# A change to a kernel

A Trainium2 kernel in Tile. Each change is traced through the code before it is run; then its result is given, and at the end why.

## The inputs

The reference program's inputs, by name, type and shape:

~~~text
x: float32 [16, 128, 512]
ctx_2048: float32 [16, 128, 512]
L0_xattn_Wq: float32 [128, 128]
L0_xattn_bq: float32 [128]
L0_xattn_Wk: float32 [128, 128]
L0_xattn_bk: float32 [128]
L0_xattn_Wv: float32 [128, 128]
L0_xattn_bv: float32 [128]
L0_xattn_Wo: float32 [128, 128]
L0_xattn_bo: float32 [128]
L0_ffn_gate_w: float32 [32, 512]
L0_ffn_w_gate_proj: float32 [32, 192, 512]
L0_ffn_w_up_proj: float32 [32, 192, 512]
L0_ffn_w_down_proj: float32 [32, 512, 192]
~~~

## The kernel

This version passes the check below.

~~~python
from contextlib import ExitStack
import numpy as np
import concourse.bass as bass
import concourse.tile as tile
from concourse import mybir
from concourse.masks import make_identity
from concourse._compat import with_exitstack
F32 = mybir.dt.float32
I32 = mybir.dt.int32
AF = mybir.ActivationFunctionType
ALU = mybir.AluOpType
AX = mybir.AxisListType
PSUM = bass.MemoryType.PSUM
P = 128
B, C, T = 16, 128, 512
HEADS, HD = 8, 16
NG, HPG = 2, 4
SLOT = 32
NT = T // P
E, I, TOPK = 32, 192, 8
IR = I - P
NK = T // P
GB = 4
NGRP = B // GB
CAP = 576
HALF = CAP // 2
NB = CAP // 32
NM = -(-CAP // P)
NSLOT = E * CAP
ZROWS = 9
FAR = float(1 << 20)
EPS = 1e-5
VW = HPG * (P + HD)
LOWEST = -3.0e38
@with_exitstack
def kernel_body(
    ctx: ExitStack,
    tc: tile.TileContext,
    x: bass.AP,
    c: bass.AP,
    wqk: bass.AP,
    bqk: bass.AP,
    wvo: bass.AP,
    bv: bass.AP,
    bo: bass.AP,
    rope: bass.AP,
    gate: bass.AP,
    route_c: bass.AP,
    wgu: bass.AP,
    wd: bass.AP,
    out: bass.AP,
):
    nc = tc.nc
    const = ctx.enter_context(tc.tile_pool(name="const", bufs=1))
    wpool = ctx.enter_context(tc.tile_pool(name="weights", bufs=3))
    dram = ctx.enter_context(tc.tile_pool(name="dram", bufs=1, space=bass.MemoryType.DRAM))
    xall = dram.tile([B * P, T], F32, tag="xall", name="xall")
    xslot = dram.tile([NSLOT, T], F32, tag="xslot", name="xslot")
    yslot = dram.tile([NSLOT, T], F32, tag="yslot", name="yslot")
    xs = [const.tile([P, T], F32, tag=f"x{b}", name=f"x{b}") for b in range(B)]
    slots = [const.tile([P, TOPK], I32, tag=f"slot{b}", name=f"slot{b}") for b in range(B)]
    w8 = [const.tile([P, TOPK], F32, tag=f"w8_{b}", name=f"w8_{b}") for b in range(B)]
    wover = const.tile([P, B, E], F32, tag="wover", name="wover")
    taken = [const.tile([P, E], F32, tag=f"taken{i}", name=f"taken{i}") for i in range(2)]
    nc.vector.memset(taken[0], 0.0)
    ident = const.tile([P, P], F32, tag="ident", name="ident")
    make_identity(nc, ident)
    eps = const.tile([P, 1], F32, tag="eps", name="eps")
    nc.vector.memset(eps, EPS)
    for b in range(GB):
        nc.sync.dma_start(xs[b], x[b])
    wqk_sb = const.tile([P, 2, 2, NG, P], F32, tag="wqk", name="wqk_sb")
    nc.sync.dma_start(wqk_sb, wqk)
    bqk_sb = const.tile([P, 2, 2, NG], F32, tag="bqk", name="bqk_sb")
    nc.sync.dma_start(bqk_sb, bqk)
    rope_sb = const.tile([P, 2, T], F32, tag="rope", name="rope_sb")
    nc.sync.dma_start(rope_sb, rope)
    wvo_sb = const.tile([P, 2, C], F32, tag="wvo", name="wvo_sb")
    nc.sync.dma_start(wvo_sb, wvo)
    bv_sb = const.tile([P, NT, C], F32, tag="bv", name="bv_sb")
    nc.sync.dma_start(bv_sb, bv)
    bo_sb = const.tile([P, 1], F32, tag="bo", name="bo_sb")
    nc.sync.dma_start(bo_sb, bo)
    gate_sb = const.tile([P, NK, E], F32, tag="gate", name="gate_sb")
    route_sb = const.tile([P, 2 * P + E], F32, tag="route", name="route_sb")
    def load_expert(e, name):
        wgu_sb = wpool.tile([P, NK, 2 * I], F32, tag="wgu", name=f"wgu{name}")
        wd_sb = wpool.tile([P, 2, T], F32, tag="wd", name=f"wd{name}")
        nc.sync.dma_start(wgu_sb, wgu[e])
        nc.sync.dma_start(wd_sb, wd[e])
        return wgu_sb, wd_sb
    with ExitStack() as actx:
        keep = actx.enter_context(tc.tile_pool(name="keep", bufs=1))
        io = actx.enter_context(tc.tile_pool(name="io", bufs=2))
        qk = actx.enter_context(tc.tile_pool(name="qk", bufs=2))
        pp = actx.enter_context(tc.tile_pool(name="pp", bufs=3))
        small = actx.enter_context(tc.tile_pool(name="small", bufs=4))
        ps_s = actx.enter_context(tc.tile_pool(name="ps_s", bufs=2, space=PSUM))
        ps_m = actx.enter_context(tc.tile_pool(name="ps_m", bufs=4, space=PSUM))
        vpads = []
        for i in range(2):
            vp = keep.tile([P, NT, NG, VW], F32, tag=f"vpad{i}", name=f"vpad{i}")
            nc.gpsimd.memset(vp, 0.0)
            for sc in range(NT):
                nc.gpsimd.memset(
                    vp[:, sc].rearrange("p g (j w) -> p g j w", w=P + HD)[:, :, :, 64 : 64 + HD], 1.0
                )
            vpads.append(vp)
        zeros = keep.tile([P, ZROWS * T], F32, tag="zeros", name="zeros")
        nc.gpsimd.memset(zeros, 0.0)
        for r in range(0, NSLOT, P * ZROWS):
            nc.scalar.dma_start(
                xslot[r : r + P * ZROWS, :].rearrange("(p r) t -> p (r t)", r=ZROWS), zeros
            )
        maxes = []
        for i in range(2):
            mc = keep.tile([P, NT, HPG, SLOT], F32, tag=f"maxes{i}", name=f"maxes{i}")
            nc.gpsimd.memset(mc, 0.0)
            maxes.append(mc)
        def norm_stats(grp, which):
            mv = small.tile([P, GB, 2], F32, tag=f"mv{which}", name=f"mv{which}_{grp}", bufs=2)
            for i in range(GB):
                st = small.tile([P, 6], F32, tag="bnst", name=f"st{which}_{grp}_{i}")
                nc.vector.bn_stats(st, xs[grp * GB + i])
                nc.vector.bn_aggr(mv[:, i, :], st)
            std = small.tile([P, GB], F32, tag="std", name=f"std{which}_{grp}", bufs=2)
            nc.scalar.activation(std, mv[:, :, 1], AF.Sqrt, bias=eps, scale=1.0)
            rstd = small.tile([P, GB], F32, tag=f"rstd{which}", name=f"rstd{which}_{grp}", bufs=2)
            nc.vector.reciprocal(rstd, std)
            return mv, rstd
        def normed(b, stats, which):
            mv, rstd = stats
            i = b % GB
            xn = io.tile([P, T], F32, tag="xn", name=f"xn{which}_{b}")
            nc.vector.tensor_scalar(
                xn, xs[b], mv[:, i, 0:1], rstd[:, i : i + 1], ALU.subtract, ALU.mult
            )
            return xn
        def values(b, cb):
            ps = ps_m.tile([P, T], F32, tag="m", name=f"psv_{b}")
            for sc in range(NT):
                nc.tensor.matmul(
                    ps[:, sc * C : (sc + 1) * C],
                    cb[:, sc * P : (sc + 1) * P],
                    wvo_sb[:, 0, :],
                    start=True,
                    stop=True,
                )
            v3 = ps.rearrange("p (s g j w) -> p s g j w", s=NT, g=NG, j=HPG)
            b3 = bv_sb.rearrange("p s (g j w) -> p s g j w", g=NG, j=HPG)
            for g in range(NG):
                nc.vector.tensor_tensor(
                    vpads[b % 2][:, :, g, :].rearrange("p s (j w) -> p s j w", w=P + HD)[:, :, :, 0:HD],
                    v3[:, :, g],
                    b3[:, :, g],
                    ALU.add,
                )
        def project(b, g, side, src):
            parts = []
            for var in range(2):
                ps = ps_m.tile([P, T], F32, tag="m", name=f"psp_{b}_{g}_{side}_{var}")
                nc.tensor.matmul(ps, wqk_sb[:, side, var, g, :], src, start=True, stop=True)
                t = qk.tile([P, T], F32, tag=f"part{var}", name=f"part_{b}_{g}_{side}_{var}")
                nc.vector.scalar_tensor_tensor(
                    t, ps, bqk_sb[:, side, var, g : g + 1], rope_sb[:, var, :], ALU.add, ALU.mult
                )
                parts.append(t)
            r = qk.tile([P, T], F32, tag=f"qk{side}", name=f"qk_{b}_{g}_{side}")
            nc.gpsimd.tensor_tensor(r, parts[0], parts[1], ALU.add)
            return r
        def unit_maxes(b, g, q, k):
            mc = maxes[g]
            for tt in range(NT):
                for jp in range(HPG // 2):
                    s = ps_s.tile([P, 2, T], F32, tag="s", name=f"s1_{b}_{g}_{tt}_{jp}")
                    for i in range(2):
                        rows = slice((2 * jp + i) * SLOT, (2 * jp + i + 1) * SLOT)
                        nc.tensor.matmul(
                            s[:, i, :], q[rows, tt * P : (tt + 1) * P], k[rows, :], start=True, stop=True
                        )
                    nc.vector.tensor_reduce(mc[:, tt, 2 * jp : 2 * jp + 2, HD], s, AX.X, ALU.max)
                    yield
            ps = ps_m.tile([P, T], F32, tag="m", name=f"psmx_{b}_{g}")
            for tt in range(NT):
                nc.tensor.transpose(
                    ps[:, tt * P : (tt + 1) * P], mc[:, tt].rearrange("p j w -> p (j w)"), ident
                )
            qa = qk.tile([P, T], F32, tag="qa", name=f"qa_{b}_{g}")
            nc.vector.tensor_tensor(qa, q, ps, ALU.subtract)
            return qa
        def unit_attend(b, g, qa, k, oT):
            av = ps_m.tile([P, T], F32, tag="m", name=f"av_{b}_{g}")
            pend = None
            def weigh(sc, jp, pr):
                for i in range(2):
                    j = 2 * jp + i
                    nc.tensor.matmul(
                        av,
                        vpads[b % 2][:, sc, g, j * P : (j + 1) * P],
                        pr[:, i, :],
                        start=(sc == 0 and jp == 1 and i == 0),
                        stop=(sc == NT - 1 and jp == 0 and i == 1),
                    )
            for sc in range(NT):
                for jp in reversed(range(HPG // 2)):
                    s = ps_s.tile([P, 2, T], F32, tag="s", name=f"s2_{b}_{g}_{sc}_{jp}")
                    for i in range(2):
                        rows = slice((2 * jp + i) * SLOT, (2 * jp + i + 1) * SLOT)
                        nc.tensor.matmul(
                            s[:, i, :], k[rows, sc * P : (sc + 1) * P], qa[rows, :], start=True, stop=True
                        )
                    pr = pp.tile([P, 2, T], F32, tag="p", name=f"p_{b}_{g}_{sc}_{jp}")
                    nc.scalar.activation(pr, s, AF.Exp, scale=HD**-0.5)
                    if pend is not None:
                        weigh(*pend)
                    pend = (sc, jp, pr)
                    yield
            weigh(*pend)
            r = io.tile([64, T], F32, tag="rden", name=f"rden_{b}_{g}")
            nc.vector.reciprocal(r, av[64:128, :])
            nc.vector.tensor_tensor(oT[g * 64 : (g + 1) * 64, :], av[0:64, :], r, ALU.mult)
        def project_out(b, oT):
            ps = ps_m.tile([P, T], F32, tag="m", name=f"pso_{b}")
            nc.tensor.matmul(ps, wvo_sb[:, 1, :], oT, start=True, stop=True)
            nc.vector.scalar_tensor_tensor(xs[b], ps, bo_sb[:, 0:1], xs[b], ALU.add, ALU.add)
        def route(b, stats):
            xn = normed(b, stats, 2)
            nc.sync.dma_start(xall[b * P : (b + 1) * P, :], xn)
            ps = ps_m.tile([P, T], F32, tag="m", name=f"pst_{b}")
            for kk in range(NK):
                nc.tensor.transpose(
                    ps[:, kk * P : (kk + 1) * P], xn[:, kk * P : (kk + 1) * P], ident
                )
            xt = io.tile([P, NK, P], F32, tag="xt", name=f"xt_{b}")
            nc.scalar.copy(xt, ps.rearrange("p (k t) -> p k t", k=NK))
            pl = ps_m.tile([P, T], F32, tag="m", name=f"psl_{b}")
            for kk in range(NK):
                nc.tensor.matmul(
                    pl[:, 0:E], xt[:, kk, :], gate_sb[:, kk, :], start=(kk == 0), stop=(kk == NK - 1)
                )
            lg = small.tile([P, E], F32, tag="lg", name=f"lg_{b}")
            nc.vector.tensor_copy(lg, pl[:, 0:E])
            top = small.tile([P, TOPK], F32, tag="top", name=f"top_{b}")
            nc.vector.max(top, lg)
            rest = small.tile([P, E], F32, tag="rest", name=f"rest_{b}")
            nc.vector.match_replace(rest, top, lg, LOWEST)
            chosen = small.tile([P, E], F32, tag="chosen", name=f"chosen_{b}")
            nc.vector.tensor_tensor(chosen, lg, rest, ALU.not_equal)
            pr = ps_m.tile([P, T], F32, tag="m", name=f"psr_{b}")
            nc.tensor.matmul(pr[:, 0:E], route_sb[:, 0:P], chosen, start=True, stop=False)
            nc.tensor.matmul(pr[:, 0:E], route_sb[:, P : 2 * P], taken[b % 2], start=False, stop=True)
            nc.vector.tensor_tensor(taken[(b + 1) % 2], taken[b % 2], chosen, ALU.add)
            fits = small.tile([P, E], F32, tag="fits", name=f"fits_{b}")
            nc.vector.scalar_tensor_tensor(fits, pr[:, 0:E], float(CAP), chosen, ALU.is_lt, ALU.mult)
            key = small.tile([P, E], F32, tag="key", name=f"key_{b}")
            nc.vector.tensor_tensor(key, pr[:, 0:E], route_sb[:, 2 * P : 2 * P + E], ALU.add)
            nc.vector.tensor_tensor(key, key, fits, ALU.mult)
            key8 = small.tile([P, TOPK], F32, tag="key8", name=f"key8_{b}")
            nc.vector.max(key8, key)
            far = small.tile([P, TOPK], F32, tag="far", name=f"far_{b}")
            nc.vector.tensor_scalar(far, key8, 0.0, FAR, ALU.is_equal, ALU.mult)
            nc.vector.scalar_tensor_tensor(slots[b], key8, -1.0, far, ALU.add, ALU.add)
            for k in range(TOPK):
                put = nc.gpsimd.indirect_dma_start(
                    out=xslot,
                    out_offset=bass.IndirectOffsetOnAxis(ap=slots[b][:, k : k + 1], axis=0),
                    in_=xn,
                    in_offset=None,
                    bounds_check=NSLOT - 1,
                    oob_is_err=False,
                )
                tc.declare_no_dep(put.ins, group="puts", reason="no slot is given twice")
                tc.add_to_no_dep_group("puts", put.ins)
            ntop = small.tile([P, 1], F32, tag="ntop", name=f"ntop_{b}")
            nc.vector.tensor_scalar_mul(ntop, top[:, 0:1], -1.0)
            ex = small.tile([P, E], F32, tag="ex", name=f"ex_{b}")
            nc.scalar.activation(ex, lg, AF.Exp, bias=ntop, scale=1.0)
            num = small.tile([P, E], F32, tag="num", name=f"num_{b}")
            nc.vector.tensor_tensor(num, ex, chosen, ALU.mult)
            den = small.tile([P, 1], F32, tag="den", name=f"den_{b}")
            nc.vector.tensor_reduce(den, num, AX.X, ALU.add)
            rden = small.tile([P, 1], F32, tag="rd", name=f"rd_{b}")
            nc.vector.reciprocal(rden, den)
            w = small.tile([P, E], F32, tag="w", name=f"w_{b}")
            nc.vector.tensor_scalar_mul(w, num, rden)
            wf = small.tile([P, E], F32, tag="wf", name=f"wf_{b}")
            nc.vector.tensor_tensor(wf, w, fits, ALU.mult)
            nc.vector.tensor_tensor(wover[:, b, :], w, wf, ALU.subtract)
            same = small.tile([P, TOPK, E], F32, tag="same", name=f"same_{b}", bufs=2)
            nc.vector.tensor_tensor(
                same,
                key.unsqueeze(1).to_broadcast([P, TOPK, E]),
                key8.unsqueeze(2).to_broadcast([P, TOPK, E]),
                ALU.is_equal,
            )
            nc.vector.tensor_tensor(same, same, wf.unsqueeze(1).to_broadcast([P, TOPK, E]), ALU.mult)
            nc.vector.tensor_reduce(w8[b], same, AX.X, ALU.add)
        stats1 = norm_stats(0, 1)
        pend = None
        oTs = {}
        def finish(unit):
            b, g, qa, k = unit
            if g == 0:
                oTs[b] = io.tile([P, T], F32, tag="oT", name=f"oT_{b}")
            yield from unit_attend(b, g, qa, k, oTs[b])
            if g == NG - 1:
                project_out(b, oTs.pop(b))
                if b % GB == GB - 1:
                    grp = b // GB
                    stats2 = norm_stats(grp, 2)
                    for bb in range(grp * GB, (grp + 1) * GB):
                        route(bb, stats2)
        for b in range(B):
            if b == 0:
                nc.sync.dma_start(gate_sb, gate)
                nc.sync.dma_start(route_sb, route_c)
            cb = io.tile([P, T], F32, tag="ctx", name=f"ctx_{b}", bufs=3)
            nc.sync.dma_start(cb, c[b])
            if b + GB < B:
                nc.sync.dma_start(xs[b + GB], x[b + GB])
            if b == GB - 1:
                ready = [load_expert(e, e) for e in range(3)]
            if b % GB == 0 and b:
                stats1 = norm_stats(b // GB, 1)
            xn = normed(b, stats1, 1)
            values(b, cb)
            for g in range(NG):
                q = project(b, g, 0, xn)
                k = project(b, g, 1, cb)
                last = finish(pend) if pend is not None else iter(())
                ahead = unit_maxes(b, g, q, k)
                while True:
                    try:
                        next(ahead)
                    except StopIteration as done:
                        pend = (b, g, done.value, k)
                        break
                    next(last, None)
                for _ in last:
                    pass
        for _ in finish(pend):
            pass
    xp = ctx.enter_context(tc.tile_pool(name="xp", bufs=2))
    hp = ctx.enter_context(tc.tile_pool(name="h", bufs=2))
    sp = ctx.enter_context(tc.tile_pool(name="silu", bufs=3))
    gp = ctx.enter_context(tc.tile_pool(name="gather", bufs=8))
    ps_u = ctx.enter_context(tc.tile_pool(name="ps_u", bufs=2, space=PSUM))
    ps_o = ctx.enter_context(tc.tile_pool(name="ps_o", bufs=2, space=PSUM))
    pf = ps_o.tile([P, T], F32, tag="y", name="ps_count")
    nc.tensor.matmul(pf[:, 0:E], route_sb[:, P : 2 * P], taken[B % 2], start=True, stop=True)
    most = const.tile([P, 1], F32, tag="most", name="most")
    nc.vector.tensor_reduce(most, pf[:, 0:E], AX.X, ALU.max)
    over = const.tile([P, 1], I32, tag="over", name="over")
    nc.vector.tensor_scalar(over, most, float(CAP), None, ALU.is_gt)
    def turned(rows, n, name):
        xg = xp.tile([P, CAP // 32, P], F32, tag="xg", name=f"xg{name}")
        xt = xp.tile([P, NK, CAP], F32, tag="xt", name=f"xt{name}")
        for a in range(4):
            nc.sync.dma_start(
                xg[32 * a : 32 * (a + 1), 0 : n // 32, :],
                rows[:, a * P : (a + 1) * P].rearrange("(b j) q -> j b q", j=32),
            )
        nc.vector.transpose(
            xt[:, :, 0:n].rearrange("p c (b j) -> p b c j", j=32),
            xg[:, 0 : n // 32, :].rearrange("p b (c i) -> p b c i", i=32),
        )
        return xt
    def expert(w, xt, n, name, emit):
        wgu_sb, wd_sb = w
        half = n // 2
        h1 = hp.tile([P, CAP], F32, tag="h1", name=f"h1_{name}")
        h2 = hp.tile([P, CAP], F32, tag="h2", name=f"h2_{name}")
        for hf in range(2):
            cols = slice(hf * half, (hf + 1) * half)
            ps = []
            for ch in range(3):
                p = ps_u.tile([P, T], F32, tag=f"u{ch}", name=f"psu_{name}_{hf}_{ch}")
                for kk in range(NK):
                    nc.tensor.matmul(
                        p[:, 0:half],
                        wgu_sb[:, kk, ch * P : (ch + 1) * P],
                        xt[:, kk, cols],
                        start=(kk == 0),
                        stop=(kk == NK - 1),
                    )
                ps.append(p)
            s1 = sp.tile([P, HALF], F32, tag="s1", name=f"s1_{name}_{hf}")
            nc.scalar.activation(s1[:, 0:half], ps[0][:, 0:half], AF.Silu)
            nc.vector.tensor_tensor(h1[:, cols], ps[1][:, 0:half], s1[:, 0:half], ALU.mult)
            s2 = sp.tile([P, HALF], F32, tag="s2", name=f"s2_{name}_{hf}")
            nc.scalar.activation(s2[IR:P, 0:half], ps[2][0:IR, 0:half], AF.Silu)
            lo = hf * half
            while lo < (hf + 1) * half:
                hi = min((lo // P + 1) * P, (hf + 1) * half)
                to = IR * (lo // P % 2)
                at = slice(lo - hf * half, hi - hf * half)
                nc.vector.tensor_tensor(
                    h2[to : to + IR, lo:hi], ps[2][IR:P, at], s2[IR:P, at], ALU.mult
                )
                lo = hi
        for m0 in range(0, -(-n // P), 2):
            ys = []
            for m in range(m0, min(m0 + 2, -(-n // P))):
                k = min(P, n - m * P)
                y = ps_o.tile([P, T], F32, tag="y", name=f"psy_{name}_{m}")
                nc.tensor.matmul(
                    y[0:k, :], h1[:, m * P : m * P + k], wd_sb[:, 0, :], start=True, stop=False
                )
                ys.append((m, k, y))
            for m, k, y in ys:
                to = IR * (m % 2)
                nc.tensor.matmul(
                    y[0:k, :],
                    h2[to : to + IR, m * P : m * P + k],
                    wd_sb[to : to + IR, 1, :],
                    start=False,
                    stop=True,
                )
            for m, k, y in ys:
                emit(m, k, y)
    for e in range(E):
        w = ready[e] if e < 3 else load_expert(e, e)
        xt = turned(xslot[e * CAP : (e + 1) * CAP, :], CAP, f"_{e}")
        yb = hp.tile([P, NM, T], F32, tag="yb", name=f"yb_{e}")
        def keep_rows(m, k, y):
            if m % 2:
                nc.vector.tensor_copy(yb[0:k, m, :], y[0:k, :])
            else:
                nc.scalar.copy(yb[0:k, m, :], y[0:k, :])
        expert(w, xt, CAP, f"{e}", keep_rows)
        full = CAP // P
        to = yslot[e * CAP : e * CAP + full * P, :].rearrange("(m p) t -> p m t", p=P)
        nc.sync.dma_start(to, yb[:, 0:full, :])
        if CAP % P:
            nc.sync.dma_start(
                yslot[e * CAP + full * P : (e + 1) * CAP, :], yb[0 : CAP % P, full, :]
            )
        if e >= E - TOPK:
            k = E - 1 - e
            for b in range(B):
                g = gp.tile([P, T], F32, tag="g", name=f"g_{k}_{b}")
                if k == TOPK - 1 and b < 8:
                    nc.gpsimd.memset(g, 0.0)
                nc.gpsimd.indirect_dma_start(
                    out=g,
                    out_offset=None,
                    in_=yslot[0 : (e + 1) * CAP, :],
                    in_offset=bass.IndirectOffsetOnAxis(ap=slots[b][:, k : k + 1], axis=0),
                    bounds_check=(e + 1) * CAP - 1,
                    oob_is_err=False,
                )
                nc.vector.scalar_tensor_tensor(
                    xs[b], g, w8[b][:, k : k + 1], xs[b], ALU.mult, ALU.add
                )
                if k == 0:
                    nc.sync.dma_start(out[b], xs[b])
    flag = nc.values_load(over[0:1, 0:1], min_val=0, max_val=1)
    with tc.If(flag > 0):
        with tc.For_i(0, E, 1) as e:
            w = load_expert(e, "_over")
            for grp in range(NGRP):
                n = GB * P
                xt = turned(xall[grp * n : (grp + 1) * n, :], n, f"_over{grp}")
                def add_rows(m, k, y):
                    b = grp * GB + m
                    nc.vector.scalar_tensor_tensor(
                        xs[b], y, wover[:, b, bass.ds(e, 1)], xs[b], ALU.mult, ALU.add
                    )
                expert(w, xt, n, f"over{grp}", add_rows)
        for b in range(B):
            nc.sync.dma_start(out[b], xs[b])
def _slots(w):
    w = np.asarray(w)
    heads = w.reshape((NG, HPG, HD) + w.shape[1:])
    swapped = np.concatenate([heads[:, :, HD // 2 :], heads[:, :, : HD // 2]], axis=2)
    r = np.zeros((2, NG, HPG, SLOT) + w.shape[1:], w.dtype)
    r[0, :, :, :HD] = heads
    r[1, :, :, :HD] = swapped
    return r.reshape((2, NG, P) + w.shape[1:])
def _rope():
    f32 = np.float32
    inv = f32(1.0) / np.power(f32(10000.0), np.arange(0, HD, 2, dtype=f32) / f32(HD))
    f = np.arange(T, dtype=f32)[None, :] * inv.astype(f32)[:, None]
    r = np.zeros((HPG, SLOT, 2, T), f32)
    half = HD // 2
    r[:, :half, 0] = r[:, half:HD, 0] = np.cos(f)
    r[:, :half, 1] = -np.sin(f)
    r[:, half:HD, 1] = np.sin(f)
    r[:, HD, 0] = 1.0
    return r.reshape(P, 2, T)
def kernel(**inputs):
    import concourse.bacc as _bacc
    from concourse.bass_utils import run_bass_kernel_spmd as _run
    a = {k: np.asarray(v) for k, v in inputs.items()}
    wqk = np.stack([_slots(a["L0_xattn_Wq"]), _slots(a["L0_xattn_Wk"])])
    bqk = np.stack([_slots(a["L0_xattn_bq"]), _slots(a["L0_xattn_bk"])])
    bqk.reshape(2, 2, NG, HPG, SLOT)[1, 0, :, :, HD] = 1.0
    gate, up = (
        a[f"L0_ffn_w_{n}_proj"].transpose(0, 2, 1).reshape(E, 4, NK, 32, I).transpose(0, 1, 3, 2, 4)
        for n in ("gate", "up")
    )
    wgu = np.concatenate([gate[..., :P], up[..., :P], gate[..., P:], up[..., P:]], axis=-1)
    wd = a["L0_ffn_w_down_proj"].transpose(0, 2, 1)
    route = np.concatenate(
        [
            np.triu(np.ones((P, P), np.float32), 1),
            np.ones((P, P), np.float32),
            np.broadcast_to(np.arange(E, dtype=np.float32) * CAP + 1, (P, E)),
        ],
        axis=1,
    )
    arrays = {
        "x": a["x"],
        "c": a["ctx_2048"],
        "wqk": wqk.transpose(4, 0, 1, 2, 3),
        "bqk": bqk.transpose(3, 0, 1, 2),
        "wvo": np.stack([a["L0_xattn_Wv"], a["L0_xattn_Wo"]]).transpose(2, 0, 1),
        "bv": np.broadcast_to(a["L0_xattn_bv"], (P, NT, C)),
        "bo": a["L0_xattn_bo"].reshape(C, 1),
        "rope": _rope(),
        "gate": a["L0_ffn_gate_w"].reshape(E, NK, P).transpose(2, 1, 0),
        "route": route,
        "wgu": wgu.reshape(E, P, NK, 2 * I),
        "wd": np.stack([wd[:, :P], np.concatenate([wd[:, P:], wd[:, P:]], axis=1)], axis=2),
    }
    nc = _bacc.Bacc("TRN2", target_bir_lowering=False, num_devices=1)
    sent, args = {}, []
    for name, v in arrays.items():
        sent[f"in_{name}_dram"] = v = np.ascontiguousarray(v)
        args.append(
            nc.dram_tensor(f"in_{name}_dram", v.shape, mybir.dt.from_np(v.dtype), kind="ExternalInput").ap()
        )
    args.append(nc.dram_tensor("out_dram", (B, C, T), F32, kind="ExternalOutput").ap())
    with tile.TileContext(nc) as tc:
        kernel_body(tc, *args)
    r = _run(nc, [sent], core_ids=[0])
    return r.results[0]["out_dram"]
~~~

## The check

Each version is built for the chip and then run in the instruction-level simulator with its race detector on. The run must end, and the outputs must be finite and agree with the reference within bounds. A version can fail by a data race, a semaphore race, a deadlock, NaN or inf, wrong values, a read of memory that it has not written, or a refusal by the build. The simulator fills memory that was never written with NaN and refuses most reads of bytes that still belong to an earlier tile. Tile gives a tile its slot at its first write; tiles of one tag take their slots in the order in which the code first writes them, while other ready work may be reordered; a deadlock over slots is found when the kernel is built.

## Change 1, to the kernel above

~~~diff
--- before.py
+++ after.py
@@ -28,7 +28,10 @@
 NM = -(-CAP // P)
 NSLOT = E * CAP
 ZROWS = 9
+ROW = 560
+WCOL, NCOL = T, T + E
 FAR = float(1 << 20)
+NOUT = B * P + CAP
 EPS = 1e-5
 VW = HPG * (P + HD)
 LOWEST = -3.0e38
@@ -46,6 +49,7 @@
     rope: bass.AP,
     gate: bass.AP,
     route_c: bass.AP,
+    number: bass.AP,
     wgu: bass.AP,
     wd: bass.AP,
     out: bass.AP,
@@ -55,11 +59,8 @@
     wpool = ctx.enter_context(tc.tile_pool(name="weights", bufs=3))
     dram = ctx.enter_context(tc.tile_pool(name="dram", bufs=1, space=bass.MemoryType.DRAM))
     xall = dram.tile([B * P, T], F32, tag="xall", name="xall")
-    xslot = dram.tile([NSLOT, T], F32, tag="xslot", name="xslot")
-    yslot = dram.tile([NSLOT, T], F32, tag="yslot", name="yslot")
+    xslot = dram.tile([NSLOT, ROW], F32, tag="xslot", name="xslot")
     xs = [const.tile([P, T], F32, tag=f"x{b}", name=f"x{b}") for b in range(B)]
-    slots = [const.tile([P, TOPK], I32, tag=f"slot{b}", name=f"slot{b}") for b in range(B)]
-    w8 = [const.tile([P, TOPK], F32, tag=f"w8_{b}", name=f"w8_{b}") for b in range(B)]
     wover = const.tile([P, B, E], F32, tag="wover", name="wover")
     taken = [const.tile([P, E], F32, tag=f"taken{i}", name=f"taken{i}") for i in range(2)]
     nc.vector.memset(taken[0], 0.0)
@@ -83,6 +84,7 @@
     nc.sync.dma_start(bo_sb, bo)
     gate_sb = const.tile([P, NK, E], F32, tag="gate", name="gate_sb")
     route_sb = const.tile([P, 2 * P + E], F32, tag="route", name="route_sb")
+    number_sb = const.tile([P, B + ZROWS], F32, tag="number", name="number_sb")
     def load_expert(e, name):
         wgu_sb = wpool.tile([P, NK, 2 * I], F32, tag="wgu", name=f"wgu{name}")
         wd_sb = wpool.tile([P, 2, T], F32, tag="wd", name=f"wd{name}")
@@ -106,12 +108,14 @@
                     vp[:, sc].rearrange("p g (j w) -> p g j w", w=P + HD)[:, :, :, 64 : 64 + HD], 1.0
                 )
             vpads.append(vp)
-        zeros = keep.tile([P, ZROWS * T], F32, tag="zeros", name="zeros")
-        nc.gpsimd.memset(zeros, 0.0)
-        for r in range(0, NSLOT, P * ZROWS):
-            nc.scalar.dma_start(
-                xslot[r : r + P * ZROWS, :].rearrange("(p r) t -> p (r t)", r=ZROWS), zeros
-            )
+        empty = keep.tile([P, ZROWS, ROW], F32, tag="empty", name="empty")
+        nc.gpsimd.memset(empty, 0.0)
+        def clear(part):
+            for r in range(part * 2 * P * ZROWS, (part + 1) * 2 * P * ZROWS, P * ZROWS):
+                nc.scalar.dma_start(
+                    xslot[r : r + P * ZROWS, :].rearrange("(p r) t -> p (r t)", r=ZROWS),
+                    empty.rearrange("p r t -> p (r t)"),
+                )
         maxes = []
         for i in range(2):
             mc = keep.tile([P, NT, HPG, SLOT], F32, tag=f"maxes{i}", name=f"maxes{i}")
@@ -131,9 +135,12 @@
         def normed(b, stats, which):
             mv, rstd = stats
             i = b % GB
-            xn = io.tile([P, T], F32, tag="xn", name=f"xn{which}_{b}")
+            if which == 2:
+                xn = io.tile([P, ROW], F32, tag="row", name=f"row_{b}", bufs=GB)
+            else:
+                xn = io.tile([P, T], F32, tag="xn", name=f"xn{which}_{b}")
             nc.vector.tensor_scalar(
-                xn, xs[b], mv[:, i, 0:1], rstd[:, i : i + 1], ALU.subtract, ALU.mult
+                xn[:, 0:T], xs[b], mv[:, i, 0:1], rstd[:, i : i + 1], ALU.subtract, ALU.mult
             )
             return xn
         def values(b, cb):
@@ -223,9 +230,10 @@
             ps = ps_m.tile([P, T], F32, tag="m", name=f"pso_{b}")
             nc.tensor.matmul(ps, wvo_sb[:, 1, :], oT, start=True, stop=True)
             nc.vector.scalar_tensor_tensor(xs[b], ps, bo_sb[:, 0:1], xs[b], ALU.add, ALU.add)
+            nc.sync.dma_start(out[b * P : (b + 1) * P, :], xs[b])
         def route(b, stats):
             xn = normed(b, stats, 2)
-            nc.sync.dma_start(xall[b * P : (b + 1) * P, :], xn)
+            nc.sync.dma_start(xall[b * P : (b + 1) * P, :], xn[:, 0:T])
             ps = ps_m.tile([P, T], F32, tag="m", name=f"pst_{b}")
             for kk in range(NK):
                 nc.tensor.transpose(
@@ -259,18 +267,8 @@
             nc.vector.max(key8, key)
             far = small.tile([P, TOPK], F32, tag="far", name=f"far_{b}")
             nc.vector.tensor_scalar(far, key8, 0.0, FAR, ALU.is_equal, ALU.mult)
-            nc.vector.scalar_tensor_tensor(slots[b], key8, -1.0, far, ALU.add, ALU.add)
-            for k in range(TOPK):
-                put = nc.gpsimd.indirect_dma_start(
-                    out=xslot,
-                    out_offset=bass.IndirectOffsetOnAxis(ap=slots[b][:, k : k + 1], axis=0),
-                    in_=xn,
-                    in_offset=None,
-                    bounds_check=NSLOT - 1,
-                    oob_is_err=False,
-                )
-                tc.declare_no_dep(put.ins, group="puts", reason="no slot is given twice")
-                tc.add_to_no_dep_group("puts", put.ins)
+            slot = small.tile([P, TOPK], I32, tag="slot", name=f"slot_{b}")
+            nc.vector.scalar_tensor_tensor(slot, key8, -1.0, far, ALU.add, ALU.add)
             ntop = small.tile([P, 1], F32, tag="ntop", name=f"ntop_{b}")
             nc.vector.tensor_scalar_mul(ntop, top[:, 0:1], -1.0)
             ex = small.tile([P, E], F32, tag="ex", name=f"ex_{b}")
@@ -281,20 +279,23 @@
             nc.vector.tensor_reduce(den, num, AX.X, ALU.add)
             rden = small.tile([P, 1], F32, tag="rd", name=f"rd_{b}")
             nc.vector.reciprocal(rden, den)
-            w = small.tile([P, E], F32, tag="w", name=f"w_{b}")
+            w = xn[:, WCOL : WCOL + E]
             nc.vector.tensor_scalar_mul(w, num, rden)
+            nc.vector.tensor_copy(xn[:, NCOL : NCOL + 1], number_sb[:, b : b + 1])
+            for k in range(TOPK):
+                put = nc.gpsimd.indirect_dma_start(
+                    out=xslot,
+                    out_offset=bass.IndirectOffsetOnAxis(ap=slot[:, k : k + 1], axis=0),
+                    in_=xn,
+                    in_offset=None,
+                    bounds_check=NSLOT - 1,
+                    oob_is_err=False,
+                )
+                tc.declare_no_dep(put.ins, group="puts", reason="no slot is given twice")
+                tc.add_to_no_dep_group("puts", put.ins)
             wf = small.tile([P, E], F32, tag="wf", name=f"wf_{b}")
             nc.vector.tensor_tensor(wf, w, fits, ALU.mult)
             nc.vector.tensor_tensor(wover[:, b, :], w, wf, ALU.subtract)
-            same = small.tile([P, TOPK, E], F32, tag="same", name=f"same_{b}", bufs=2)
-            nc.vector.tensor_tensor(
-                same,
-                key.unsqueeze(1).to_broadcast([P, TOPK, E]),
-                key8.unsqueeze(2).to_broadcast([P, TOPK, E]),
-                ALU.is_equal,
-            )
-            nc.vector.tensor_tensor(same, same, wf.unsqueeze(1).to_broadcast([P, TOPK, E]), ALU.mult)
-            nc.vector.tensor_reduce(w8[b], same, AX.X, ALU.add)
         stats1 = norm_stats(0, 1)
         pend = None
         oTs = {}
@@ -314,10 +315,15 @@
             if b == 0:
                 nc.sync.dma_start(gate_sb, gate)
                 nc.sync.dma_start(route_sb, route_c)
+                nc.sync.dma_start(number_sb, number)
+                nc.vector.tensor_copy(empty[:, :, NCOL], number_sb[:, B : B + ZROWS])
             cb = io.tile([P, T], F32, tag="ctx", name=f"ctx_{b}", bufs=3)
             nc.sync.dma_start(cb, c[b])
             if b + GB < B:
                 nc.sync.dma_start(xs[b + GB], x[b + GB])
+            if b == 1:
+                for part in range(8):
+                    clear(part)
             if b == GB - 1:
                 ready = [load_expert(e, e) for e in range(3)]
             if b % GB == 0 and b:
@@ -343,9 +349,8 @@
     xp = ctx.enter_context(tc.tile_pool(name="xp", bufs=2))
     hp = ctx.enter_context(tc.tile_pool(name="h", bufs=2))
     sp = ctx.enter_context(tc.tile_pool(name="silu", bufs=3))
-    gp = ctx.enter_context(tc.tile_pool(name="gather", bufs=8))
-    ps_u = ctx.enter_context(tc.tile_pool(name="ps_u", bufs=2, space=PSUM))
-    ps_o = ctx.enter_context(tc.tile_pool(name="ps_o", bufs=2, space=PSUM))
+    ps_u = ctx.enter_context(tc.tile_pool(name="ps_u", bufs=4, space=PSUM))
+    ps_o = ctx.enter_context(tc.tile_pool(name="ps_o", bufs=4, space=PSUM))
     pf = ps_o.tile([P, T], F32, tag="y", name="ps_count")
     nc.tensor.matmul(pf[:, 0:E], route_sb[:, P : 2 * P], taken[B % 2], start=True, stop=True)
     most = const.tile([P, 1], F32, tag="most", name="most")
@@ -365,8 +370,21 @@
             xg[:, 0 : n // 32, :].rearrange("p b (c i) -> p b c i", i=32),
         )
         return xt
-    def expert(w, xt, n, name, emit):
-        wgu_sb, wd_sb = w
+    def slot_notes(e):
+        full = CAP // P
+        notes = xp.tile([P, NM, E + 1], F32, tag="notes", name=f"notes_{e}")
+        rows = xslot[e * CAP : (e + 1) * CAP, WCOL : NCOL + 1]
+        nc.sync.dma_start(
+            notes[:, 0:full, :], rows[0 : full * P, :].rearrange("(m p) w -> p m w", p=P)
+        )
+        rest = CAP - full * P
+        nc.sync.dma_start(notes[0:rest, full, :], rows[full * P :, :])
+        to = xp.tile([P, NM], I32, tag="to", name=f"to_{e}")
+        nc.vector.tensor_copy(to[:, 0:full], notes[:, 0:full, E])
+        nc.vector.tensor_copy(to[0:rest, full : full + 1], notes[0:rest, full, E : E + 1])
+        return notes, to
+    def up(w, xt, n, name):
+        wgu_sb = w[0]
         half = n // 2
         h1 = hp.tile([P, CAP], F32, tag="h1", name=f"h1_{name}")
         h2 = hp.tile([P, CAP], F32, tag="h2", name=f"h2_{name}")
@@ -374,7 +392,7 @@
             cols = slice(hf * half, (hf + 1) * half)
             ps = []
             for ch in range(3):
-                p = ps_u.tile([P, T], F32, tag=f"u{ch}", name=f"psu_{name}_{hf}_{ch}")
+                p = ps_u.tile([P, T], F32, tag="u", name=f"psu_{name}_{hf}_{ch}")
                 for kk in range(NK):
                     nc.tensor.matmul(
                         p[:, 0:half],
@@ -398,6 +416,10 @@
                     h2[to : to + IR, lo:hi], ps[2][IR:P, at], s2[IR:P, at], ALU.mult
                 )
                 lo = hi
+        return h1, h2
+    def down(w, h, n, name, emit):
+        wd_sb = w[1]
+        h1, h2 = h
         for m0 in range(0, -(-n // P), 2):
             ys = []
             for m in range(m0, min(m0 + 2, -(-n // P))):
@@ -418,44 +440,42 @@
                 )
             for m, k, y in ys:
                 emit(m, k, y)
+    def settle(e, w, h, notes, to):
+        yb = hp.tile([P, NM, T], F32, tag="yb", name=f"yb_{e}")
+        def weighted(m, k, y):
+            if m % 2:
+                nc.vector.tensor_scalar_mul(yb[0:k, m, :], y[0:k, :], notes[0:k, m, e : e + 1])
+            else:
+                nc.scalar.activation(
+                    yb[0:k, m, :], y[0:k, :], AF.Copy, scale=notes[0:k, m, e : e + 1]
+                )
+            add = nc.gpsimd.indirect_dma_start(
+                out=out,
+                out_offset=bass.IndirectOffsetOnAxis(ap=to[0:k, m : m + 1], axis=0),
+                in_=yb[0:k, m, :],
+                in_offset=None,
+                compute_op=ALU.add,
+            )
+            tc.declare_no_dep(add.ins, group=f"adds{e}", reason="no row is in two slots of an expert")
+            tc.add_to_no_dep_group(f"adds{e}", add.ins)
+        down(w, h, CAP, f"{e}", weighted)
+    pend = None
+    ahead = turned(xslot[0:CAP, 0:T], CAP, "_0"), slot_notes(0)
     for e in range(E):
         w = ready[e] if e < 3 else load_expert(e, e)
-        xt = turned(xslot[e * CAP : (e + 1) * CAP, :], CAP, f"_{e}")
-        yb = hp.tile([P, NM, T], F32, tag="yb", name=f"yb_{e}")
-        def keep_rows(m, k, y):
-            if m % 2:
-                nc.vector.tensor_copy(yb[0:k, m, :], y[0:k, :])
-            else:
-                nc.scalar.copy(yb[0:k, m, :], y[0:k, :])
-        expert(w, xt, CAP, f"{e}", keep_rows)
-        full = CAP // P
-        to = yslot[e * CAP : e * CAP + full * P, :].rearrange("(m p) t -> p m t", p=P)
-        nc.sync.dma_start(to, yb[:, 0:full, :])
-        if CAP % P:
-            nc.sync.dma_start(
-                yslot[e * CAP + full * P : (e + 1) * CAP, :], yb[0 : CAP % P, full, :]
-            )
-        if e >= E - TOPK:
-            k = E - 1 - e
-            for b in range(B):
-                g = gp.tile([P, T], F32, tag="g", name=f"g_{k}_{b}")
-                if k == TOPK - 1 and b < 8:
-                    nc.gpsimd.memset(g, 0.0)
-                nc.gpsimd.indirect_dma_start(
-                    out=g,
-                    out_offset=None,
-                    in_=yslot[0 : (e + 1) * CAP, :],
-                    in_offset=bass.IndirectOffsetOnAxis(ap=slots[b][:, k : k + 1], axis=0),
-                    bounds_check=(e + 1) * CAP - 1,
-                    oob_is_err=False,
-                )
-                nc.vector.scalar_tensor_tensor(
-                    xs[b], g, w8[b][:, k : k + 1], xs[b], ALU.mult, ALU.add
-                )
-                if k == 0:
-                    nc.sync.dma_start(out[b], xs[b])
+        xt, notes = ahead
+        if e + 1 < E:
+            rows = xslot[(e + 1) * CAP : (e + 2) * CAP, 0:T]
+            ahead = turned(rows, CAP, f"_{e + 1}"), slot_notes(e + 1)
+        h = up(w, xt, CAP, f"{e}")
+        if pend is not None:
+            settle(*pend)
+        pend = (e, w, h, *notes)
+    settle(*pend)
     flag = nc.values_load(over[0:1, 0:1], min_val=0, max_val=1)
     with tc.If(flag > 0):
+        for b in range(B):
+            nc.vector.memset(xs[b], 0.0)
         with tc.For_i(0, E, 1) as e:
             w = load_expert(e, "_over")
             for grp in range(NGRP):
@@ -466,9 +486,9 @@
                     nc.vector.scalar_tensor_tensor(
                         xs[b], y, wover[:, b, bass.ds(e, 1)], xs[b], ALU.mult, ALU.add
                     )
-                expert(w, xt, n, f"over{grp}", add_rows)
+                down(w, up(w, xt, n, f"over{grp}"), n, f"over{grp}", add_rows)
         for b in range(B):
-            nc.sync.dma_start(out[b], xs[b])
+            nc.gpsimd.dma_start(out[b * P : (b + 1) * P, :], xs[b], accum_op=ALU.add)
 def _slots(w):
     w = np.asarray(w)
     heads = w.reshape((NG, HPG, HD) + w.shape[1:])
@@ -509,6 +529,13 @@
         ],
         axis=1,
     )
+    number = np.concatenate(
+        [
+            np.arange(B * P).reshape(B, P).T,
+            B * P + np.arange(P * ZROWS).reshape(P, ZROWS) % CAP,
+        ],
+        axis=1,
+    ).astype(np.float32)
     arrays = {
         "x": a["x"],
         "c": a["ctx_2048"],
@@ -520,6 +547,7 @@
         "rope": _rope(),
         "gate": a["L0_ffn_gate_w"].reshape(E, NK, P).transpose(2, 1, 0),
         "route": route,
+        "number": number,
         "wgu": wgu.reshape(E, P, NK, 2 * I),
         "wd": np.stack([wd[:, :P], np.concatenate([wd[:, P:], wd[:, P:]], axis=1)], axis=2),
     }
@@ -530,8 +558,8 @@
         args.append(
             nc.dram_tensor(f"in_{name}_dram", v.shape, mybir.dt.from_np(v.dtype), kind="ExternalInput").ap()
         )
-    args.append(nc.dram_tensor("out_dram", (B, C, T), F32, kind="ExternalOutput").ap())
+    args.append(nc.dram_tensor("out_dram", (NOUT, T), F32, kind="ExternalOutput").ap())
     with tile.TileContext(nc) as tc:
         kernel_body(tc, *args)
     r = _run(nc, [sent], core_ids=[0])
-    return r.results[0]["out_dram"]
+    return r.results[0]["out_dram"][: B * P].reshape(B, C, T)
~~~

### Trace

1. The diff, hunk by hunk.
 - Constants: `ROW = 560`, `WCOL, NCOL = T, T + E` (512, 544), `NOUT = B * P + CAP` (2624).
 - DRAM: `xslot` becomes [18432, 560] and `yslot` goes; the const tiles `slots` and `w8` go too.
 - New constant `number_sb` [128, 25].
 - `zeros` becomes `empty` [128, 9, 560], and `clear(part)` runs at b == 1.
 - `normed` with which == 2 takes tag `row`, bufs 4.
 - `project_out` stores `xs[b]` into `out`.
 - `route`: `slot` moves to pool `small`, `w` becomes a slice of `xn`, the puts move after it, and `same` goes.
 - Tail: PSUM tags `u` and `y` with 4 buffers each; `slot_notes`, `up`, `down` and `settle`; accumulating scatters into `out`; expert e-1 settles after `up(e)`.
 - Overflow branch: `xs` zeroed, then `accum_op=ALU.add`.
 - Host: `number`, and `out_dram` of 2624 rows, sliced on return.

2. Clearing `xslot`. Each DMA covers 128*9 = 1152 rows. Part 0 covers r = 0 and 1152, part 4 starts at 9216, and part 7 covers 16128 and 17280, ending at 18432 = NSLOT. `nc.gpsimd.memset(empty, 0.0)` writes every column, and the copy into `empty[:, :, NCOL]` takes 9 numbers per partition from columns 16..24. Its source DMA is traced just before it at b == 0. Row p*9+j gets 2048 + (p*9+j) % 576. Since 1152 = 2*576, each expert's 576 slots get 576 different numbers, 2048..2623. Clearing is traced at b == 1 and the first puts follow b == 3, so Tile orders them through `xslot`. This closes.

3. SBUF during attention, in bytes per partition.
 - const: xs 32768, wover 2048, taken 256, ident 512, wqk 4096, rope 4096, wvo 1024, bv 2048, gate 512, route 1152, number 128, small ones about 160: 48800.
 - weights: 3*(6144+4096) = 30720.
 - keep: 36864 + 20160 + 4096 = 61120.
 - io: xn 4096, ctx 6144, rden 4096, oT 4096, xt 4096, row 4*2240 = 8960: 31488.
 - qk 20480; pp 12288; small about 5440.
 The sum is about 210336 against about 208 KiB, the usable size that the Trainium skill's SBUF page gives. It fits by about 2.5 KB. In the expert phase the attention pools are gone, so that sum is smaller.

4. The row tile. Who writes its 560 columns? `normed` writes `xn[:, 0:T]`, columns 0..511. `nc.vector.tensor_scalar_mul(w, num, rden)` writes 512..543. `nc.vector.tensor_copy(xn[:, NCOL : NCOL + 1], number_sb[:, b : b + 1])` writes 544. Nothing writes 545..559: there is no memset of tag `row`. The put has `in_=xn`, the full [128, 560] tile, and its target is the full row of `xslot`. For row_0 (the first of four slots) the 15 trailing floats in each partition were never written. row_4 reuses that slot, and columns 545..559 are again unwritten. Does a later mask help? The consumer takes `WCOL : NCOL + 1`, columns 512..544, so the values are never used in arithmetic, but the DMA does read the bytes. `bounds_check=NSLOT - 1` drops whole rows only. The read is therefore real, on the first put of b == 0 in the first routed group. The zeros that `empty` put in those DRAM columns are overwritten by the unwritten bytes.

5. Scatter targets. `to` is the row number. A real slot carries b*128+p below 2048, from `np.arange(B * P).reshape(B, P).T`. `project_out` writes rows 0..2047 of `out`. Empty slots address 2048..2623. Which instruction writes these first? None: `project_out` covers 16*128 rows, and the overflow branch the same range. `compute_op=ALU.add` reads its destination, as the Trainium skill's DMA page says of accumulating DMAs. So an empty slot adds 0 to a row that the kernel never wrote. If that memory holds the simulator's NaN, the sum is NaN in a row that the host later slices off. This is a second unwritten read, later than step 4; it depends on the output buffer's initial contents and on an expert with fewer than 576 tokens. The mean load is 2048*8/32 = 512, so empty slots are expected.

6. Scatter ordering. That page warns about repeated destinations within one DMA and about accumulates in flight beside each other. Within expert e, every token has at most one slot and the empty numbers are distinct, so the group `adds{e}` has disjoint rows. Between experts the groups differ, so Tile keeps the edge through `out`. The overflow adds come after them through the same tensor. No lost add is found.

7. Three generations of `notes`. At trip e = 1, `slot_notes(2)` is traced before `settle(0)`, with bufs = 2 in `xp`. notes_2 waits for notes_0, whose last readers are in `settle(0)`. Those need h1_0, h2_0, w_0, yb_0 and `y` banks, none of which waits on notes_2. Ready work may pass a waiting first write, so `settle(0)` can go ahead. A middle trip e = 16 has the same form, and e = 31 traces no new notes. h1 and h2 hold two generations in two buffers. Weights at e = 3 need the slots of expert 0's: `wgu` is released by `up(0)` in trip 0, `wd` by `settle(0)` in trip 1. No cycle, though the overlap is reduced.

8. PSUM. `ps_u` 4 banks plus `ps_o` 4 banks is 8. `up` holds three `u` tiles at once and `down` two `y` tiles, so each fits its tag.

9. Operands. `notes[0:k, m, e : e + 1]` is a [k, 1] scale, legal for ScalarE and VectorE. The last chunk has k = 64 and `rest` = 64 rows of `notes` and `to`, both written. Empty rows have weight 0 and finite y, from zero inputs. In `weighted`, `e` is the argument of `settle`, so the delayed call uses the right column. With xs zeroed before the overflow loop, x is not counted twice.

10. Weighing. Routing, slot numbers, sums and space hold up. The fault met first is the put's read of columns 545..559, certain on every schedule; after it comes the add onto `out` rows 2048 and up. Both are reads of memory without a writer, though neither value reaches a returned row, so a simulator that lets DMAs carry such bytes would still show right results. The forecast is a refusal over unwritten memory.

Verdict before the run: it reads memory that it has not written, or goes out of bounds (chance of passing: 36 in 100).

### Result

The version read memory that it had not written, or went out of bounds.

~~~text
RuntimeError: Attempt to read data for sbuf tensor row_0_1324 (id: 217) accessed memory that's partially uninitialized
~~~

## Trying a fix

Step 4 found this fault: `row_0` in the message is the tile that the first put reads whole through `in_=xn`, columns 545..559 unwritten. A repair must write those columns before the puts; step 5's accumulated rows 2048..2623 of `out` lack a first write too.

~~~diff
--- before.py
+++ after.py
@@ -283,4 +283,5 @@
             nc.vector.tensor_scalar_mul(w, num, rden)
             nc.vector.tensor_copy(xn[:, NCOL : NCOL + 1], number_sb[:, b : b + 1])
+            nc.vector.memset(xn[:, NCOL + 1 : ROW], 0.0)
             for k in range(TOPK):
                 put = nc.gpsimd.indirect_dma_start(
@@ -325,4 +326,8 @@
                 for part in range(8):
                     clear(part)
+                nc.scalar.dma_start(
+                    out[B * P : NOUT, :].rearrange("(p r) t -> p r t", r=ZROWS),
+                    empty[0 : CAP // ZROWS, :, 0:T],
+                )
             if b == GB - 1:
                 ready = [load_expert(e, e) for e in range(3)]
~~~

The memset completes all 560 columns in every generation of `row`, before the puts. The added store covers 64 * 9 = 576 rows of `out` with zeros, before the first accumulate. Neither edit adds a tile, so the space total of step 3 stands. What remains open lies past the first put: the accumulating scatters, their groups and the delayed `settle` have not yet run. A pass is more likely than not. Chance of passing: 72 in 100.

The patched version passed the check.

The pass confirms that the tile's padding was the fault: the memset gives it a writer, which cures the read. It gives up no part of the change. "A repair must write those columns" is too strong: `ROW = 545` would leave no such column. The pass does not prove a need for the zero store into `out`. The patched version was not run on a chip.

## Why change 1 failed

The deciding rule is the check's own: a DMA's read of partly unwritten SBUF, like the put's here, is refused, whether or not the bytes are used later. Before the change `xn` had T columns, all written by `normed`, so the put with `in_=xn` was covered.

On a chip only the checker objects, by the code: `turned` takes columns `0:T` and `slot_notes` takes `WCOL : NCOL + 1`, so the padding is copied into `xslot` but never used. That is not run.

The trace in hindsight. Step 4 decided it: its list of writers against the full width of the tile holds, and so does its point that a later mask does not take back the read.

As for step 5's second doubt, the add onto rows of `out` that no earlier instruction wrote: the failing run stopped at the SBUF read, and the patched version stores zeros there first. Those rows are sliced off on return. The pass also leaves no build refusal over the space or slots of steps 3 and 7.

To carry over. When a change widens a tile or a read of it, list for each read, a DMA's included, an earlier writer of every byte that it takes, padding included, even if no consumer uses the padding. In an SBUF tile that a DMA reads, bytes without a writer must be written first or left out of the read.
